# Two-layer GNN kernel: edge, node and output projections over pairs of 64-wide rows, recast with block-diagonal weights over the full 128-row contraction

A Trainium2 kernel in Tile, reviewed for correctness before it was run.

## The reference

~~~python
import numpy as np
import jax
import jax.numpy as jnp
def _softmax(x, axis=-1):
    return jax.nn.softmax(x, axis=axis)
def _gelu(x):
    return jax.nn.gelu(x, approximate=True)
def _silu(x):
    return jax.nn.silu(x)
def _sigmoid(x):
    return jax.nn.sigmoid(x)
def _layernorm(x, axis=-1, eps=1e-05):
    m = jnp.mean(x, axis=axis, keepdims=True)
    v = jnp.var(x, axis=axis, keepdims=True)
    return (x - m) / jnp.sqrt(v + eps)
def _scatter_add(tgt, idx, src, axis=0):
    return tgt.at[idx].add(src)
def _segment_sum(src, seg, n):
    return jax.ops.segment_sum(src, seg, n)
kernel_name = 'mk_gnn_preln_d2_gnn_r8_45eb65'
def setup_inputs(seed: int=0):
    np.random.seed(seed)
    _w = jnp.asarray
    def _rec_inputs():
        import jax
        import jax.numpy as jnp
        _gk = jax.random.key(seed)
        x = -0.000202 + 1 * jax.random.normal(jax.random.fold_in(_gk, 1), (12500, 64), jnp.float32)
        src = jax.random.randint(jax.random.fold_in(_gk, 2), (200000,), 0, 12500, jnp.int32)
        dst = jax.random.randint(jax.random.fold_in(_gk, 3), (200000,), 0, 12500, jnp.int32)
        _o = jnp.argsort(dst, stable=True)
        src = src[_o]
        dst = dst[_o]
        edge_attr_64 = -9.77346e-05 + 0.999888 * jax.random.normal(jax.random.fold_in(_gk, 12), (200000, 64), jnp.float32)
        return (x, src, dst, edge_attr_64)
    x, src, dst, edge_attr_64 = _rec_inputs()
    def _L0_gnn_setup():
        import jax, jax.numpy as jnp
        import numpy as np
        N = 12500
        E = 200000
        DIN = 64
        HID = 64
        OUT = 64
        def _sage_conv(x, src, dst, Wl, Wr, b):
            agg = jax.ops.segment_sum(x[src], dst, num_segments=N)
            cnt = jax.ops.segment_sum(jnp.ones((src.shape[0],), x.dtype), dst, num_segments=N)
            mean = agg / jnp.maximum(cnt, 1.0)[:, None]
            return mean @ Wl.T + b + x @ Wr.T
        key = jax.random.key(seed)
        ks = jax.random.split(key, 9)
        x = jax.random.normal(ks[0], (N, DIN), dtype=jnp.float32)
        edge_index = jax.random.randint(ks[1], (2, E), 0, N, dtype=jnp.int64)
        s1 = 1.0 / np.sqrt(DIN)
        s2 = 1.0 / np.sqrt(HID)
        W1l = jax.random.uniform(ks[2], (HID, DIN), jnp.float32, -s1, s1)
        W1r = jax.random.uniform(ks[3], (HID, DIN), jnp.float32, -s1, s1)
        b1 = jax.random.uniform(ks[4], (HID,), jnp.float32, -s1, s1)
        W2l = jax.random.uniform(ks[5], (OUT, HID), jnp.float32, -s2, s2)
        W2r = jax.random.uniform(ks[6], (OUT, HID), jnp.float32, -s2, s2)
        b2 = jax.random.uniform(ks[7], (OUT,), jnp.float32, -s2, s2)
        return {'x': x, 'edge_index': edge_index, 'W1l': W1l, 'W1r': W1r, 'b1': b1, 'W2l': W2l, 'W2r': W2r, 'b2': b2}
    _L0_gnn_all = _L0_gnn_setup()
    _L0_gnn_in = {k: v for k, v in _L0_gnn_all.items() if k in ('W1l', 'W1r', 'b1', 'W2l', 'W2r', 'b2')}
    del _L0_gnn_all
    def _L1_gnn_setup():
        import jax, jax.numpy as jnp
        import numpy as np
        N_NODES = 6250
        N_EDGES = 100000
        D = 64
        OUT_DIM = 64
        IN_DIM = 3 * D
        def _segment_mean(data, segment_ids, num_segments):
            sums = jax.ops.segment_sum(data, segment_ids, num_segments=num_segments, indices_are_sorted=True)
            counts = jax.ops.segment_sum(jnp.ones((data.shape[0],), dtype=data.dtype), segment_ids, num_segments=num_segments, indices_are_sorted=True)
            return sums / jnp.maximum(counts, 1.0)[:, None]
        key = jax.random.key(seed)
        k1, k2, k3, k4, k5, k6, k7, k8 = jax.random.split(key, 8)
        n_embed = jax.random.normal(k1, (N_NODES, D), dtype=jnp.float32)
        e_embed = jax.random.normal(k2, (N_EDGES, D), dtype=jnp.float32)
        senders = jnp.sort(jax.random.randint(k3, (N_EDGES,), 0, N_NODES))
        receivers = jax.random.randint(k4, (N_EDGES,), 0, N_NODES)
        W1 = jax.random.normal(k5, (IN_DIM, OUT_DIM), dtype=jnp.float32) / np.sqrt(IN_DIM)
        b1 = jnp.zeros((OUT_DIM,), dtype=jnp.float32)
        W2 = jax.random.normal(k6, (OUT_DIM, OUT_DIM), dtype=jnp.float32) / np.sqrt(OUT_DIM)
        b2 = jnp.zeros((OUT_DIM,), dtype=jnp.float32)
        return {'n_embed': n_embed, 'e_embed': e_embed, 'senders': senders, 'receivers': receivers, 'W1': W1, 'b1': b1, 'W2': W2, 'b2': b2}
    _L1_gnn_all = _L1_gnn_setup()
    _L1_gnn_in = {k: v for k, v in _L1_gnn_all.items() if k in ('W1', 'b1', 'W2', 'b2')}
    del _L1_gnn_all
    return {'x': x, 'src': src, 'dst': dst, 'edge_attr_64': edge_attr_64, 'L0_gnn_W1l': _L0_gnn_in['W1l'], 'L0_gnn_W1r': _L0_gnn_in['W1r'], 'L0_gnn_b1': _L0_gnn_in['b1'], 'L0_gnn_W2l': _L0_gnn_in['W2l'], 'L0_gnn_W2r': _L0_gnn_in['W2r'], 'L0_gnn_b2': _L0_gnn_in['b2'], 'L1_gnn_W1': _L1_gnn_in['W1'], 'L1_gnn_b1': _L1_gnn_in['b1'], 'L1_gnn_W2': _L1_gnn_in['W2'], 'L1_gnn_b2': _L1_gnn_in['b2']}
def reference(x, src, dst, edge_attr_64, L0_gnn_W1l, L0_gnn_W1r, L0_gnn_b1, L0_gnn_W2l, L0_gnn_W2r, L0_gnn_b2, L1_gnn_W1, L1_gnn_b1, L1_gnn_W2, L1_gnn_b2):
    import jax
    import jax.numpy as jnp
    def _L0_gnn_ref(x, edge_index, W1l, W1r, b1, W2l, W2r, b2):
        import jax, jax.numpy as jnp
        import numpy as np
        N = 12500
        E = 200000
        DIN = 64
        HID = 64
        OUT = 64
        def _sage_conv(x, src, dst, Wl, Wr, b):
            agg = jax.ops.segment_sum(x[src], dst, num_segments=N)
            cnt = jax.ops.segment_sum(jnp.ones((src.shape[0],), x.dtype), dst, num_segments=N)
            mean = agg / jnp.maximum(cnt, 1.0)[:, None]
            return mean @ Wl.T + b + x @ Wr.T
        src, dst = (edge_index[0], edge_index[1])
        h = jax.nn.relu(_sage_conv(x, src, dst, W1l, W1r, b1))
        out = _sage_conv(h, src, dst, W2l, W2r, b2)
        return out
    def _L1_gnn_ref(n_embed, e_embed, senders, receivers, W1, b1, W2, b2):
        import jax, jax.numpy as jnp
        import numpy as np
        N_NODES = 6250
        N_EDGES = 100000
        D = 64
        OUT_DIM = 64
        IN_DIM = 3 * D
        def _segment_mean(data, segment_ids, num_segments):
            sums = jax.ops.segment_sum(data, segment_ids, num_segments=num_segments, indices_are_sorted=True)
            counts = jax.ops.segment_sum(jnp.ones((data.shape[0],), dtype=data.dtype), segment_ids, num_segments=num_segments, indices_are_sorted=True)
            return sums / jnp.maximum(counts, 1.0)[:, None]
        inp = jnp.concatenate([n_embed[senders], n_embed[receivers], e_embed], axis=-1)
        h = jax.nn.relu(inp @ W1 + b1)
        msg = h @ W2 + b2
        return _segment_mean(msg, senders, n_embed.shape[0])
    edge_index = jnp.stack([src, dst])
    h = jnp.maximum(_layernorm(x, axis=-1), 0.0)
    x = x + _L0_gnn_ref(h, edge_index, L0_gnn_W1l, L0_gnn_W1r, L0_gnn_b1, L0_gnn_W2l, L0_gnn_W2r, L0_gnn_b2)
    h = jnp.maximum(_layernorm(x, axis=-1), 0.0)
    x = x + _L1_gnn_ref(h, edge_attr_64, src, dst, L1_gnn_W1, L1_gnn_b1, L1_gnn_W2, L1_gnn_b2)
    return x
~~~

## The kernel before

This version failed with a data race:

~~~text
PsumBankConflict: PSUM bank conflict (core 0): PE WRITE(pM_30721) and the earlier PE WRITE(pM_30721) both use PSUM bank 7, partitions 0-31, and nothing orders them: the earlier instruction is PE instruction #6481 and engine PE is only synchronized with PE instructions through #6480. PSUM collision: two Tensor Engine matmuls from different row tiles (stationary operands at SBUF partitions 0 and 64, tiling mode 64x128) write the same PSUM bank quadrant (partitions 0-127 and 0-127) without ordering. The PE array runs different row tiles of one tiling mode concurrently; on trn2 this is NRT error 1004 (PSUM_COLLISION) at 4 or more fp32 columns per matmul and silently wrong sums at 1-2 columns. Order the two with a semaphore wait, or put them on different banks. (neuron-cc's scheduler fences such pairs, in a pass concourse does not run; Tile serializes the accesses to each PSUM bank.)
Prior Instruction I-30722 :  PE Matmult wait:S[Activation_49]>=442 out=[dt.float32@pM_30721_set:[[512, 128], [1, 128]]] in=[dt.float32@wsr_124_set:[[128, 64], [1, 128]], dt.float32@h2_t_30719_set:[[256, 64], [1, 128]]] start_tensor_calc=True stop_tensor_calc=True tile_size=(64, 128) tile_position=(0, 0) 
Current Instruction I-30723 :  PE Matmult out=[dt.float32@pM_30721_set+128:[[512, 128], [1, 128]]] in=[dt.float32@wsr_124_set+8192:[[128, 64], [1, 128]], dt.float32@h2_t_30719_set+16384:[[256, 64], [1, 128]]] start_tensor_calc=True stop_tensor_calc=True tile_size=(64, 128) tile_position=(64, 0) 
~~~

~~~python
from contextlib import ExitStack
import concourse.bass as bass
import concourse.tile as tile
from concourse import mybir
from concourse._compat import with_exitstack
from concourse.masks import make_identity
FT = mybir.dt.float32
I32 = mybir.dt.int32
AF = mybir.ActivationFunctionType
OP = mybir.AluOpType
AX = mybir.AxisListType
@with_exitstack
def kernel_body(
    ctx: ExitStack,
    tc: tile.TileContext,
    x: bass.AP,
    src: bass.AP,
    dst: bass.AP,
    edge: bass.AP,
    w1l: bass.AP,
    w1r: bass.AP,
    b1: bass.AP,
    w2l: bass.AP,
    w2r: bass.AP,
    b2: bass.AP,
    lw1: bass.AP,
    lb1: bass.AP,
    lw2: bass.AP,
    lb2: bass.AP,
    out: bass.AP,
):
    nc = tc.nc
    P = 128
    N, D = x.shape
    E = src.shape[0]
    W = D + 1
    NJ = -(-N // P)
    NP = NJ * P
    FULL = N // NJ
    REST = N - FULL * NJ
    CH = 14
    NCH = NJ // CH
    assert NJ % CH == 0 and FULL == P - 1
    ET = E // P
    ER = E - ET * P
    K = 8
    batches = [(P, t, min(K, ET - t)) for t in range(0, ET, K)]
    if ER:
        batches.append((ER, ET, 1))
    C = K
    ROWS = NP + P
    consts = ctx.enter_context(tc.tile_pool(name="consts", bufs=1))
    dram = ctx.enter_context(tc.tile_pool(name="dram", bufs=1, space=bass.MemoryType.DRAM))
    psum = ctx.enter_context(tc.tile_pool(name="psum", bufs=1, space=bass.MemoryType.PSUM))
    ctx.enter_context(tc.manual_schedule())
    ident = consts.tile([P, P], FT, name="ident")
    make_identity(nc, ident)
    before_i = consts.tile([P, P], I32, name="before_i")
    nc.gpsimd.iota(before_i, pattern=[[-1, P]], base=0, channel_multiplier=1)
    before = consts.tile([P, P], FT, name="before")
    nc.vector.tensor_scalar(before, before_i, 0, None, op0=OP.is_gt)
    spare_i = consts.tile([P, 1], I32, name="spare_i")
    nc.gpsimd.iota(spare_i, pattern=[[0, 1]], base=NP, channel_multiplier=1)
    spare = consts.tile([P, 1], FT, name="spare")
    nc.vector.tensor_copy(spare, spare_i)
    def row_halves(j0, j1, ap, sb):
        body = ap[0:FULL * NJ].rearrange("(p j) d -> p j d", j=NJ)
        cut = FULL // 16 * 16
        yield body[0:cut, j0:j1], sb[0:cut, j0:j1]
        yield body[cut:FULL, j0:j1], sb[cut:FULL, j0:j1]
        last = min(j1, REST)
        if last > j0:
            yield ap[FULL * NJ + j0:FULL * NJ + last].unsqueeze(0), sb[FULL:P, j0:last]
    xs = consts.tile([P, NJ, D], FT, name="xs")
    nc.vector.memset(xs[96:P, REST:NJ], 0.0)
    for s in range(NCH):
        for a, t in row_halves(s * CH, (s + 1) * CH, x, xs):
            nc.sync.dma_start(t, a)
    ids = {}
    for name, ap in (("src", src), ("dst", dst)):
        i = consts.tile([P, ET + 1], I32, name=f"{name}_i")
        nc.scalar.dma_start(i[:, :ET], ap[0:P * ET].rearrange("(p t) -> p t", t=ET))
        f = consts.tile([P, ET + 1], FT, name=f"{name}_f")
        nc.vector.tensor_copy(f[:, :ET], i[:, :ET])
        if ER:
            nc.scalar.dma_start(i[:ER, ET:], ap[P * ET:E].unsqueeze(1))
            nc.vector.tensor_copy(f[:ER, ET:], i[:ER, ET:])
        ids[name] = (i, f)
    wcat = []
    for n, (l, r) in enumerate(((w1l, w1r), (w2l, w2r))):
        raw = consts.tile([D, 2, D], FT, name=f"wraw{n}")
        nc.scalar.dma_start(raw[:, 0], l)
        nc.scalar.dma_start(raw[:, 1], r)
        p = psum.tile([P, 512], FT, name="pA", bufs=2)
        nc.tensor.transpose(p[:, :D], raw.rearrange("o a d -> o (a d)"), ident[:D, :D])
        w = consts.tile([P, D], FT, name=f"wcat{n}")
        nc.vector.tensor_copy(w, p[:, :D])
        wcat.append(w)
    wsr = consts.tile([P, 2, D], FT, name="wsr")
    we = consts.tile([P, D], FT, name="we")
    wo = consts.tile([P, D], FT, name="wo")
    for h in (slice(0, D), slice(D, P)):
        nc.scalar.dma_start(wsr[h, 0], lw1[0:D])
        nc.scalar.dma_start(wsr[h, 1], lw1[D:2 * D])
        nc.scalar.dma_start(we[h], lw1[2 * D:3 * D])
        nc.scalar.dma_start(wo[h], lw2)
    bias = []
    for n, b in enumerate((b1, b2, lb1, lb2)):
        t = consts.tile([P, D], FT, name=f"bias{n}")
        nc.scalar.dma_start(t, b.partition_broadcast(P))
        bias.append(t)
    zeros = consts.tile([P, ROWS // P * 5], FT, name="zeros")
    nc.vector.memset(zeros, 0.0)
    def zeroed(name, width):
        tables = []
        for c in range(C):
            t = dram.tile([ROWS, width], FT, name=f"{name}{c}")
            flat = t.rearrange("(p r) w -> p (r w)", p=P)
            n = zeros.shape[1]
            total = ROWS // P * width
            for k in range(0, total, n):
                m = min(n, total - k)
                nc.sync.dma_start(flat[:, k:k + m], zeros[:, :m])
            tables.append(t)
        return tables
    def store_rows(table, s, t):
        nc.sync.dma_start(
            table.rearrange("(p j) d -> p j d", j=NJ)[:, s * CH:(s + 1) * CH], t)
    h_tab = dram.tile([NP, D], FT, name="h_tab")
    g_tab = dram.tile([NP, D], FT, name="g_tab")
    a_tab = dram.tile([NP, D], FT, name="a_tab")
    b_tab = dram.tile([NP, D], FT, name="b_tab")
    hs = consts.tile([P, NJ, 2, D], FT, name="hs")
    rcnt = consts.tile([P, NJ], FT, name="rcnt")
    dst_row = consts.tile([P, ET + 1], I32, name="dst_row")
    def scratch(name):
        return tc.tile_pool(name=name, bufs=2)
    def bc(ap, n):
        return ap.unsqueeze(2).to_broadcast([ap.shape[0], ap.shape[1], n])
    def rows(b, n):
        return b.unsqueeze(1).to_broadcast([P, n, D])
    def layernorm_relu(work, o, v):
        st = work.tile([P, 3, CH], FT, name="ln_st")
        nc.vector.tensor_reduce(st[:, 0], v, AX.X, OP.add)
        nc.vector.tensor_scalar(st[:, 0], st[:, 0], 1.0 / D, None, op0=OP.mult)
        xc = work.tile([P, CH, D], FT, name="ln_xc")
        nc.vector.tensor_sub(xc, v, bc(st[:, 0], D))
        sq = work.tile([P, CH, D], FT, name="ln_sq")
        nc.scalar.activation(sq, xc, AF.Square)
        nc.vector.tensor_reduce(st[:, 1], sq, AX.X, OP.add)
        nc.vector.tensor_scalar(st[:, 1], st[:, 1], 1.0 / D, 1e-5, op0=OP.mult, op1=OP.add)
        nc.scalar.activation(st[:, 2], st[:, 1], AF.Sqrt)
        nc.vector.reciprocal(st[:, 1], st[:, 2])
        nc.vector.tensor_mul(sq, xc, bc(st[:, 1], D))
        nc.scalar.activation(o, sq, AF.Relu)
    def edge_sums(work, key, gather, tables, counts, row):
        f = ids[key][1]
        ROWS_OF, SEL = {}, {}
        def select(b):
            p, t0, k = batches[b]
            pi = psum.tile([P, K, P], FT, name="pI", bufs=2)
            for c in range(k):
                nc.tensor.transpose(pi[:p, c, :p], f[:p, t0 + c:t0 + c + 1].to_broadcast([p, p]),
                                    ident[:p, :p])
            s = work.tile([P, K, P], FT, name="sel", bufs=3)
            fk = f[:p, t0:t0 + k]
            nc.vector.tensor_tensor(s[:p, :k, :p], pi[:p, :k, :p], bc(fk, p), op=OP.is_equal)
            if not counts:
                SEL[b] = (s, None)
                return
            m = work.tile([P, K, P], FT, name="selm")
            nc.vector.tensor_mul(m[:p, :k, :p], s[:p, :k, :p],
                                 before[:p, :p].unsqueeze(1).to_broadcast([p, k, p]))
            st = work.tile([P, 3, K], FT, name="sel_st", bufs=3)
            nc.vector.tensor_reduce(st[:p, 0, :k], s[:p, :k, :p], AX.X, OP.add)
            nc.vector.tensor_reduce(st[:p, 1, :k], m[:p, :k, :p], AX.X, OP.max)
            nc.vector.tensor_sub(st[:p, 2, :k], spare[:p].to_broadcast([p, k]), fk)
            nc.vector.tensor_mul(st[:p, 2, :k], st[:p, 2, :k], st[:p, 1, :k])
            nc.vector.tensor_add(row[:p, t0:t0 + k], st[:p, 2, :k], fk)
            SEL[b] = (s, st)
        def add(b):
            p, t0, k = batches[b]
            s, st = SEL.pop(b)
            r = ROWS_OF.pop(b)()
            pa = psum.tile([P, 512], FT, name="pA", bufs=2).rearrange("p (k d) -> p k d", d=D)
            for c in range(k):
                nc.tensor.matmul(pa[:p, c, :], s[:p, c, :p], r[:p, c, :], start=True, stop=True)
            width = W if counts else D
            pay = work.tile([P, K, width], FT, name=f"pay{width}", bufs=3)
            nc.scalar.copy(pay[:p, :k, :D], pa[:p, :k, :])
            if counts:
                nc.vector.tensor_copy(pay[:p, :k, D:W], st[:p, 0, :k].unsqueeze(2))
            for c in range(k):
                nc.gpsimd.indirect_dma_start(
                    out=tables[c][:], out_offset=bass.IndirectOffsetOnAxis(
                        ap=row[:p, t0 + c:t0 + c + 1], axis=0),
                    in_=pay[:p, c, :], in_offset=None, compute_op=OP.add)
        AHEAD = 2
        for b in range(AHEAD):
            ROWS_OF[b] = gather(work, b)
        select(0)
        for b in range(len(batches)):
            if b + AHEAD < len(batches):
                ROWS_OF[b + AHEAD] = gather(work, b + AHEAD)
            if b + 1 < len(batches):
                select(b + 1)
            add(b)
    def take(t, table, key, b):
        p, t0, k = batches[b]
        for c in range(k):
            nc.gpsimd.indirect_dma_start(
                out=t[:p, c, :], out_offset=None, in_=table[:],
                in_offset=bass.IndirectOffsetOnAxis(
                    ap=ids[key][0][:p, t0 + c:t0 + c + 1], axis=0))
    def neighbours(table):
        def gather(work, b):
            r = work.tile([P, K, D], FT, name="rows", bufs=4)
            take(r, table, "src", b)
            return lambda: r
        return gather
    def edge_hidden(work, b):
        p, t0, k = batches[b]
        e = work.tile([P, K, D], FT, name="edges", bufs=4)
        if p == P:
            a = edge[0:P * ET].rearrange("(p t) d -> p t d", t=ET)[:, t0:t0 + k]
        else:
            a = edge[P * ET:E].unsqueeze(1)
        nc.sync.dma_start(e[:p, :k], a)
        ra = work.tile([P, K, D], FT, name="rows", bufs=4)
        take(ra, a_tab, "src", b)
        rb = work.tile([P, K, D], FT, name="rows_b", bufs=4)
        take(rb, b_tab, "dst", b)
        def finish():
            pe = psum.tile([P, 512], FT, name="pE").rearrange("p (q d) -> p q d", d=P)
            et = work.tile([P, K // 2, P], FT, name="edges_t")
            pairs, odd = divmod(k, 2)
            for q in range(pairs):
                nc.tensor.transpose(pe[:, q, :p], e[:p, 2 * q:2 * q + 2, :].rearrange("p a d -> p (a d)"),
                                    ident[:p, :p])
            if pairs:
                nc.scalar.copy(et[:, :pairs, :p], pe[:, :pairs, :p])
            if odd:
                nc.tensor.transpose(pe[:D, pairs, :p], e[:p, k - 1, :], ident[:p, :p])
                nc.scalar.copy(et[:D, pairs, :p], pe[:D, pairs, :p])
            pm = psum.tile([P, 512], FT, name="pM").rearrange("p (k d) -> p k d", d=D)
            for c in range(k):
                h = slice(c % 2 * D, c % 2 * D + D)
                nc.tensor.matmul(pm[:p, c, :], et[h, c // 2, :p], we[h, :], start=True, stop=True)
            nc.vector.tensor_add(ra[:p, :k], ra[:p, :k], rb[:p, :k])
            nc.vector.tensor_add(ra[:p, :k], ra[:p, :k], pm[:p, :k])
            r = work.tile([P, K, D], FT, name="hidden")
            nc.scalar.activation(r[:p, :k], ra[:p, :k], AF.Relu)
            return r
        return finish
    def total(work, tables, s, width):
        o = work.tile([P, CH * W], FT, name="parts_sum")
        half = CH // 2 * width
        for g in range(2):
            v = work.tile([P, C, CH // 2 * W], FT, name="parts")
            for c in range(C):
                a = tables[c][0:NP].rearrange("(p j) w -> p (j w)", j=NJ)
                nc.sync.dma_start(v[:, c, :half], a[:, (2 * s + g) * half:(2 * s + g + 1) * half])
            n = C // 2
            while n > 1:
                nc.vector.tensor_add(v[:, :n, :half], v[:, :n, :half], v[:, n:2 * n, :half])
                n //= 2
            nc.vector.tensor_add(o[:, g * half:(g + 1) * half], v[:, 0, :half], v[:, 1, :half])
        return o[:, :CH * width].rearrange("p (j w) -> p j w", w=width)
    def sage(work, tables, width, w, b, finish):
        for s in range(NCH):
            j0 = s * CH
            cols = slice(j0, j0 + CH)
            v = total(work, tables, s, width)
            if width == W:
                c = work.tile([P, CH], FT, name="cnt")
                nc.vector.tensor_scalar(c, v[:, :, D], 1.0, None, op0=OP.max)
                nc.vector.reciprocal(rcnt[:, cols], c)
            nc.vector.tensor_mul(hs[:, cols, 0], v[:, :, :D], bc(rcnt[:, cols], D))
            o = work.tile([P, CH, D], FT, name="conv")
            for g in range(0, CH, 7):
                n = min(7, CH - g)
                pt = psum.tile([P, K, P], FT, name="pI", bufs=2)
                for c in range(n):
                    nc.tensor.transpose(pt[:, c], hs[:, j0 + g + c].rearrange("p a d -> p (a d)"), ident)
                ct = work.tile([P, 7, P], FT, name="hs_t")
                nc.scalar.copy(ct[:, :n], pt[:, :n])
                po = psum.tile([P, 512], FT, name="pA", bufs=2).rearrange("p (k d) -> p k d", d=D)
                for c in range(n):
                    nc.tensor.matmul(po[:, c], ct[:, c], w, start=True, stop=True)
                nc.vector.tensor_add(o[:, g:g + n], po[:, :n], rows(b, n))
            finish(work, s, cols, o)
    with scratch("in") as work:
        for s in range(NCH):
            cols = slice(s * CH, (s + 1) * CH)
            layernorm_relu(work, hs[:, cols, 1], xs[:, cols])
            store_rows(h_tab, s, hs[:, cols, 1])
    sum1 = zeroed("sum1_", W)
    sum2 = zeroed("sum2_", D)
    sum3 = zeroed("sum3_", W)
    with scratch("edges1") as work:
        edge_sums(work, "dst", neighbours(h_tab), sum1, True, dst_row)
    def after_conv1(work, s, cols, o):
        nc.scalar.activation(hs[:, cols, 1], o, AF.Relu)
        store_rows(g_tab, s, hs[:, cols, 1])
    with scratch("conv1") as work:
        sage(work, sum1, W, wcat[0], bias[0], after_conv1)
    with scratch("edges2") as work:
        edge_sums(work, "dst", neighbours(g_tab), sum2, False, dst_row)
    def after_conv2(work, s, cols, o):
        nc.vector.tensor_add(xs[:, cols], xs[:, cols], o)
        h = work.tile([P, CH, D], FT, name="h2")
        layernorm_relu(work, h, xs[:, cols])
        a = work.tile([P, CH, D], FT, name="a_out")
        b = work.tile([P, CH, D], FT, name="b_out")
        for g in range(0, CH, 4):
            n = min(4, CH - g)
            pt = psum.tile([P, 512], FT, name="pE").rearrange("p (q d) -> p q d", d=P)
            for q in range(n // 2):
                nc.tensor.transpose(pt[:, q], h[:, g + 2 * q:g + 2 * q + 2].rearrange("p a d -> p (a d)"), ident)
            ht = work.tile([P, 2, P], FT, name="h2_t")
            nc.scalar.copy(ht[:, :n // 2], pt[:, :n // 2])
            po = psum.tile([P, 512], FT, name="pM").rearrange("p (k d) -> p k d", d=P)
            for c in range(n):
                r = slice(c % 2 * D, c % 2 * D + D)
                nc.tensor.matmul(po[:, c], ht[r, c // 2], wsr[r].rearrange("p a d -> p (a d)"),
                                 start=True, stop=True)
            nc.scalar.copy(a[:, g:g + n], po[:, :n, :D])
            nc.vector.tensor_add(b[:, g:g + n], po[:, :n, D:], rows(bias[2], n))
        store_rows(a_tab, s, a)
        store_rows(b_tab, s, b)
    with scratch("conv2") as work:
        sage(work, sum2, D, wcat[1], bias[1], after_conv2)
    src_row = dst_row
    with scratch("edges3") as work:
        edge_sums(work, "src", edge_hidden, sum3, True, src_row)
    with scratch("out") as work:
        for s in range(NCH):
            cols = slice(s * CH, (s + 1) * CH)
            v = total(work, sum3, s, W)
            c = work.tile([P, 3, CH], FT, name="cnt3")
            nc.vector.tensor_scalar(c[:, 0], v[:, :, D], 1.0, None, op0=OP.max)
            nc.vector.reciprocal(c[:, 1], c[:, 0])
            nc.vector.tensor_scalar(c[:, 2], v[:, :, D], 1.0, None, op0=OP.min)
            m = work.tile([P, CH, D], FT, name="h2")
            nc.vector.tensor_mul(m, v[:, :, :D], bc(c[:, 1], D))
            o = work.tile([P, CH, D], FT, name="conv")
            nc.vector.tensor_mul(o, rows(bias[3], CH), bc(c[:, 2], D))
            nc.vector.tensor_add(o, o, xs[:, cols])
            for g in range(0, CH, 8):
                n = min(8, CH - g)
                pt = psum.tile([P, 512], FT, name="pE").rearrange("p (q d) -> p q d", d=P)
                for q in range(n // 2):
                    nc.tensor.transpose(pt[:, q], m[:, g + 2 * q:g + 2 * q + 2].rearrange("p a d -> p (a d)"), ident)
                mt = work.tile([P, 4, P], FT, name="m_t")
                nc.scalar.copy(mt[:, :n // 2], pt[:, :n // 2])
                po = psum.tile([P, 512], FT, name="pM").rearrange("p (k d) -> p k d", d=D)
                for c in range(n):
                    r = slice(c % 2 * D, c % 2 * D + D)
                    nc.tensor.matmul(po[:, c], mt[r, c // 2], wo[r], start=True, stop=True)
                nc.vector.tensor_add(xs[:, s * CH + g:s * CH + g + n], o[:, g:g + n], po[:, :n])
            for a, t in row_halves(s * CH, (s + 1) * CH, out, xs):
                nc.sync.dma_start(a, t)
_INS = ['x', 'src', 'dst', 'edge_attr_64', 'L0_gnn_W1l', 'L0_gnn_W1r', 'L0_gnn_b1', 'L0_gnn_W2l',
        'L0_gnn_W2r', 'L0_gnn_b2', 'L1_gnn_W1', 'L1_gnn_b1', 'L1_gnn_W2', 'L1_gnn_b2']
_OUTS = [((12500, 64), 'float32')]
def kernel(**inputs):
    import numpy as _np
    import concourse.bacc as _bacc
    import concourse.tile as _tile
    from concourse import mybir as _mybir
    from concourse.bass_utils import run_bass_kernel_spmd as _run
    nc = _bacc.Bacc("TRN2", target_bir_lowering=False, num_devices=1)
    arrays, args = {}, []
    for name in _INS:
        a = _np.ascontiguousarray(inputs[name])
        arrays[f"in_{name}_dram"] = a
        args.append(nc.dram_tensor(f"in_{name}_dram", a.shape, _mybir.dt.from_np(a.dtype), kind="ExternalInput").ap())
    for i, (shape, dtype) in enumerate(_OUTS):
        dt = _mybir.dt.from_np(_np.dtype(dtype))
        args.append(nc.dram_tensor(f"out_{i}_dram", shape, dt, kind="ExternalOutput").ap())
    with _tile.TileContext(nc) as tc:
        kernel_body(tc, *args)
    r = _run(nc, [arrays], core_ids=[0])
    got = tuple(r.results[0][f"out_{i}_dram"] for i in range(len(_OUTS)))
    return got[0]
~~~

## The change

The kernel transposes rows two at a time, so one 128-partition tile holds the features of two edges or nodes. Each projection now multiplies that whole tile by a block-diagonal weight, built in `wsr`, `we` and `wo` by a memset and two sets of DMAs. One matmul with a 128-row contraction gives both results side by side in PSUM. This replaces pairs of 64-row matmuls at partitions 0 and 64, so every matmul into a bank uses the same row tile; a leftover single edge keeps a 64-row matmul at partition 0.

~~~diff
--- before.py
+++ after.py
@@ -95,16 +95,18 @@
         nc.tensor.transpose(p[:, :D], raw.rearrange("o a d -> o (a d)"), ident[:D, :D])
         w = consts.tile([P, D], FT, name=f"wcat{n}")
         nc.vector.tensor_copy(w, p[:, :D])
         wcat.append(w)
-    wsr = consts.tile([P, 2, D], FT, name="wsr")
-    we = consts.tile([P, D], FT, name="we")
-    wo = consts.tile([P, D], FT, name="wo")
-    for h in (slice(0, D), slice(D, P)):
-        nc.scalar.dma_start(wsr[h, 0], lw1[0:D])
-        nc.scalar.dma_start(wsr[h, 1], lw1[D:2 * D])
-        nc.scalar.dma_start(we[h], lw1[2 * D:3 * D])
-        nc.scalar.dma_start(wo[h], lw2)
+    wsr = consts.tile([P, 2, 2, D], FT, name="wsr")
+    we = consts.tile([P, 2, D], FT, name="we")
+    wo = consts.tile([P, 2, D], FT, name="wo")
+    for t in (wsr, we, wo):
+        nc.vector.memset(t, 0.0)
+    for n, h in enumerate((slice(0, D), slice(D, P))):
+        nc.scalar.dma_start(wsr[h, n, 0], lw1[0:D])
+        nc.scalar.dma_start(wsr[h, n, 1], lw1[D:2 * D])
+        nc.scalar.dma_start(we[h, n], lw1[2 * D:3 * D])
+        nc.scalar.dma_start(wo[h, n], lw2)
     bias = []
     for n, b in enumerate((b1, b2, lb1, lb2)):
         t = consts.tile([P, D], FT, name=f"bias{n}")
         nc.scalar.dma_start(t, b.partition_broadcast(P))
@@ -242,11 +244,12 @@
             if odd:
                 nc.tensor.transpose(pe[:D, pairs, :p], e[:p, k - 1, :], ident[:p, :p])
                 nc.scalar.copy(et[:D, pairs, :p], pe[:D, pairs, :p])
             pm = psum.tile([P, 512], FT, name="pM").rearrange("p (k d) -> p k d", d=D)
-            for c in range(k):
-                h = slice(c % 2 * D, c % 2 * D + D)
-                nc.tensor.matmul(pm[:p, c, :], et[h, c // 2, :p], we[h, :], start=True, stop=True)
+            for q in range(pairs):
+                nc.tensor.matmul(pm[:p, 2 * q:2 * q + 2], et[:, q, :p], we, start=True, stop=True)
+            if odd:
+                nc.tensor.matmul(pm[:p, k - 1], et[:D, pairs, :p], we[:D, 0], start=True, stop=True)
             nc.vector.tensor_add(ra[:p, :k], ra[:p, :k], rb[:p, :k])
             nc.vector.tensor_add(ra[:p, :k], ra[:p, :k], pm[:p, :k])
             r = work.tile([P, K, D], FT, name="hidden")
             nc.scalar.activation(r[:p, :k], ra[:p, :k], AF.Relu)
@@ -319,12 +322,10 @@
                 nc.tensor.transpose(pt[:, q], h[:, g + 2 * q:g + 2 * q + 2].rearrange("p a d -> p (a d)"), ident)
             ht = work.tile([P, 2, P], FT, name="h2_t")
             nc.scalar.copy(ht[:, :n // 2], pt[:, :n // 2])
             po = psum.tile([P, 512], FT, name="pM").rearrange("p (k d) -> p k d", d=P)
-            for c in range(n):
-                r = slice(c % 2 * D, c % 2 * D + D)
-                nc.tensor.matmul(po[:, c], ht[r, c // 2], wsr[r].rearrange("p a d -> p (a d)"),
-                                 start=True, stop=True)
+            for q in range(n // 2):
+                nc.tensor.matmul(po[:, 2 * q:2 * q + 2], ht[:, q], wsr, start=True, stop=True)
             nc.scalar.copy(a[:, g:g + n], po[:, :n, :D])
             nc.vector.tensor_add(b[:, g:g + n], po[:, :n, D:], rows(bias[2], n))
         store_rows(a_tab, s, a)
         store_rows(b_tab, s, b)
@@ -353,11 +354,10 @@
                     nc.tensor.transpose(pt[:, q], m[:, g + 2 * q:g + 2 * q + 2].rearrange("p a d -> p (a d)"), ident)
                 mt = work.tile([P, 4, P], FT, name="m_t")
                 nc.scalar.copy(mt[:, :n // 2], pt[:, :n // 2])
                 po = psum.tile([P, 512], FT, name="pM").rearrange("p (k d) -> p k d", d=D)
-                for c in range(n):
-                    r = slice(c % 2 * D, c % 2 * D + D)
-                    nc.tensor.matmul(po[:, c], mt[r, c // 2], wo[r], start=True, stop=True)
+                for q in range(n // 2):
+                    nc.tensor.matmul(po[:, 2 * q:2 * q + 2], mt[:, q], wo, start=True, stop=True)
                 nc.vector.tensor_add(xs[:, s * CH + g:s * CH + g + n], o[:, g:g + n], po[:, :n])
             for a, t in row_halves(s * CH, (s + 1) * CH, out, xs):
                 nc.sync.dma_start(a, t)
 _INS = ['x', 'src', 'dst', 'edge_attr_64', 'L0_gnn_W1l', 'L0_gnn_W1r', 'L0_gnn_b1', 'L0_gnn_W2l',
~~~

## The check

The check is the build for the chip, then a run in the instruction-level simulator with its race detector on. The run must end, and the outputs must be finite and agree with the reference within bounds. The ways it can end:

A. it passes
B. a data race: two accesses to the same memory (SBUF, PSUM or DRAM) that nothing orders, a PSUM bank conflict among them
C. a semaphore race: a wait that different increments can meet, or an increment or clear that is not ordered with a wait and can change what the wait sees
D. deadlock or hang: instructions wait on each other for ever, whether the build finds the cycle, the simulator stops, or the run times out
E. NaN or inf turns up in an output or on the way
F. wrong values: finite, but they differ from the reference by more than the check allows
G. a read of memory that was never written or still holds another tile's data, or an access out of bounds
H. the build refuses the kernel: no space, an operand or instruction that the hardware rules do not allow, or a check of the builder such as low-precision accumulation
I. the chip stops the program with an error

## The review, before the run

The earlier run stopped at the second matmul of the first `po` group in conv2. The "in", edges1, conv1 and edges2 phases therefore ran clean. What is new to the simulator is the rest of conv2, edges3, the output phase and the changed setup.

**Row tiles.** The reported collision needed stationary operands at partitions 0 and 64 in one bank. The three new loops use `et[:, q, :p]`, `ht[:, q]` and `mt[:, q]`, all 128 rows from partition 0. E = 200000 gives ET = 1562 and ER = 64, so the batches are 195 of k=8, one of k=2 and one of p=64, k=1. `odd` is set only in the last, where `pairs` is 0. `we[:D, 0]` is then the only matmul into that `pm`, so no `pm` tile mixes tiling modes.

**Block layout.** `wsr[h, n, 0]` and `wsr[h, n, 1]` put the weights for rows 0-63 in block 0 and those for rows 64-127 in block 1. The memset zeroes the other blocks. `po[:, 2q:2q+2]` is 256 columns in the order (node, sender/receiver half, d), which matches `po[:, :n, :D]` and `po[:, :n, D:]`. `we` and `wo` give 128 columns for two rows. Results stay in one bank: 512 fp32 columns at most over the loop.

**Zeros times garbage.** A full contraction needs all 128 stationary rows finite. `et[:, :pairs, :p]`, `ht[:, :n // 2]` and `mt[:, :n // 2]` are copied from complete transposes. Node groups are 4, 4, 4, 2 and output groups 8, 6, all even, so no row is dropped.

**Setup order.** The memsets precede the DMAs into the same tiles, and Tile orders the overlapping writes. VectorE's earlier work waits only on scalar DMAs issued before these, GpSimd's setup and the weight transposes, so there is no cycle.

**Space.** The three weights grow by 1 KiB per partition in total. Constants come to about 115 KB and the largest scratch (conv2) to about 89 KB, against roughly 208 KiB (about 213 KB) usable. PSUM is 2 + 4 + 1 + 1 = 8 banks.

**Shapes at the builder.** `we` [128,2,64] matches `pm[:p, 2q:2q+2]`. `wsr` is [128,2,2,64] against an output of [128,2,128]. The element counts agree and the memory is contiguous, but the previous flattening `rearrange` is gone. A builder that compares shapes rather than free sizes would refuse it.

**Bank 7 readers.** `nc.scalar.copy(a[:, g:g+n], po[:, :n, :D])` and `nc.vector.tensor_add(b..., po[:, :n, D:], ...)` read one bank from two engines. The Trainium skill's "PSUM — Partial Sum Buffer" counts read against read as a collision. Tile serializes same-bank pairs of two engines within a tensor, so this should be ordered, but earlier phases never exercised it.

**edges3.** Gathers run two batches ahead. `rows`, `rows_b` and `edges` have 4 slots for 3 live batches, and each slot's last reader comes earlier in program order. `pE` and `pM` have one slot each, used sequentially. Scatter rows are unique per DMA: duplicates go to `spare`, at most 12544 + 127 = 12671 < 12672. Reuse of `dst_row` as `src_row` is a tracked write after read.

**Values.** `a_tab` takes W1[0:64] and is gathered by src. `b_tab` takes W1[64:128] plus the bias and is gathered by dst. The mean is taken before W2, and `b2` is scaled by min(cnt, 1), which equals the reference's mean of messages, empty segments included. Padding rows start at zero and layernorm keeps them finite.

Least trusted: the unflattened `wsr` operand in conv2, then the two readers of `po`.

A 74%, B 9%, C 1%, D 3%, E 1%, F 3%, G 1%, H 7%, I 1%.

Forecast: A

## The result

The version passed the check.

## Why

The earlier run decides the main question. Its message names two matmuls with stationary operands "at SBUF partitions 0 and 64, tiling mode 64x128", writing one bank quadrant with no order between them. The offsets are those of `c = 0` and `c = 1`: `+128` columns in the output and `+8192` elements in the weights, which is 64 rows of 128.

**Row tiles.** The three paired loops now take the whole tile, for example `nc.tensor.matmul(po[:, 2 * q:2 * q + 2], ht[:, q], wsr, start=True, stop=True)`. With 128 stationary rows only one row tile exists.

The same shape had already run clean. In conv1, `nc.tensor.matmul(po[:, c], ct[:, c], w, start=True, stop=True)` puts seven 128-row matmuls into one bank. The earlier run got past conv1, since conv2 reads what edges2 built from `g_tab`. Keeping the half-height slices `et[h, c // 2, :p]` in edges3 would have left the same kind of pair there (not run).

**The leftover edge.** `if odd:` uses 64 rows at partition 0. The batches are 195 with k = 8, one with k = 2 and one with k = 1, so `odd` occurs only where `pairs` is 0. The bank's previous user is another `pM` tile, and that tag has one slot, so the slot's release separates the two.

**Start flags.** Every matmul keeps `start=True`, so a later one clears the written-bits of the whole bank. No matmul here accumulates onto an earlier one, and the data already written stays.

**Block layout.** `nc.scalar.dma_start(we[h, n], lw1[2 * D:3 * D])` places rows 0-63 in block 0 and rows 64-127 in block 1. Writing block 0 for both halves would give the sum of two edges in one place and zeros in the other, hence wrong values (not run).

**Zero blocks.** `nc.vector.memset(t, 0.0)` stands before the DMAs, and Tile orders overlapping writes. Without it the off-diagonal blocks would be read unwritten. After the DMAs it would wipe the weights (both not run).

**Neighbours in one contraction.** Each paired result now includes zero times the other row, so that row must be finite. The copies into `et`, `ht` and `mt` come from complete transposes. The padding nodes start from `nc.vector.memset(xs[96:P, REST:NJ], 0.0)`, and `op0=OP.max` with 1.0 keeps their divisor nonzero.

**Even groups.** `range(n // 2)` covers every row because the groups are 4, 4, 4, 2 in conv2 and 8, 6 at the end. An odd `CH` would leave a `po` column unwritten and still read (not run).

**Operand shape.** The builder accepted `wsr` as [128, 2, 2, 64] against an output of [128, 2, 128], and the values agree with the reference.

**Space.** PSUM is full at 2 + 4 + 1 + 1 = 8 banks, and the weights add 1 KiB per partition. The build accepted both.

The pass does not settle how a 64-row and a 128-row matmul in one bank would fare, since no batch mixes them. Nor does it show which wait separates the two readers of `po`, or whether the detector reports read against read.

## On a chip

The Trainium skill's "PSUM — Partial Sum Buffer" says that two engines reading one bank quadrant at once also collide on silicon; the ScalarE and VectorE reads of `po` rest on Tile's ordering, and the earlier tool message's "Tile serializes the accesses to each PSUM bank" does not name reads. "ScalarE: Activation LUTs" gives the square root a loose error budget, though it reports at most 58 ULP measured over [1, 2), so the layernorm's accuracy on a chip is open. Nothing shown is a chip run.

## The review in hindsight

The forecast was right. The deciding step was under "Row tiles": it listed the three new operands as "all 128 rows from partition 0" and then counted the batches to show that `odd` meets only `pairs` equal to 0. That closed both the reported collision and the one remaining half-height matmul into `pm`.

Three places could have been tighter. The place it trusted least, the unflattened `wsr`, was left as a guess about the builder; the pass shows that the shape is accepted, and no code above it would have settled the point.

The review never worked out the `start=True` flags, although most groups still put two or more matmuls into one bank and each clears the bank's written-bits. The point is harmless here because nothing accumulates, but it belonged on the list.

It is right to call the failing matmul "the second matmul of the first `po` group", though it gave no count. The offsets show the second matmul of a group, and the transposes and matmuls before that group's first matmul add up to 2 + 3126 + 196 + 3126 + 28 + 2 = 6480, which makes that first matmul the message's #6481.

For row against row tile, a stronger argument was at hand: conv1 already ran seven full-height matmuls into one bank without complaint.

## What to carry to other kernels

When matmuls of one tiling mode with stationary operands at different start partitions write the same PSUM bank quadrant, program order on the Tensor Engine does not keep their writes apart. The tool message names a semaphore wait or different banks; this version gave them all the full 128 rows instead.

A block-diagonal weight does the last of these, but it brings its own checks: the blocks off the diagonal must be zero (a memset of the whole tile, where it supplies the zeros, must come before the weight blocks are written), every contracted row must be finite, and a row left over from the pairs must be handled apart or paired with a zeroed row. Count the leftover trip with real sizes to see whether a half-height matmul still shares a bank with full-height ones.
